# A change to a kernel

A Trainium2 kernel in raw Bass. Each change is traced through the code before it is run; then its result is given, and at the end why.

## The inputs

From the reference program:

~~~python
kernel_name = 'mk_gnn_preln_d2_gnn_r32_62fa8a'
~~~

The reference program's inputs, by name, type and shape:

~~~text
x: float32 [1250, 128]
src: int32 [20000]
dst: int32 [20000]
edge_attr_4: float32 [20000, 4]
L0_gnn_W: float32 [128, 128]
L0_gnn_b_W: float32 [128]
L0_gnn_a_src: float32 [128]
L0_gnn_a_dst: float32 [128]
L0_gnn_a_b: float32 [1]
L0_gnn_res_W: float32 [128, 128]
L0_gnn_res_b: float32 [128]
L0_gnn_Wi: float32 [384, 128]
L0_gnn_Wh_g: float32 [384, 128]
L0_gnn_bi: float32 [384]
L0_gnn_bh: float32 [384]
L1_gnn_W_edge: float32 [4, 128, 128]
L1_gnn_b_edge: float32 [4, 128]
L1_gnn_W_ih: float32 [384, 128]
L1_gnn_W_hh: float32 [384, 128]
L1_gnn_b_ih: float32 [384]
L1_gnn_b_hh: float32 [384]
~~~

## The kernel

This version passes the check below. Parts that the changes do not touch are left out, as marked.

~~~python
from contextlib import ExitStack
from collections import namedtuple
import numpy as np
import concourse.bass as bass
from concourse import mybir
ALU = mybir.AluOpType
ACT = mybir.ActivationFunctionType
AX = mybir.AxisListType
F32 = mybir.dt.float32
F16 = mybir.dt.float16
BF16 = mybir.dt.bfloat16
F8 = mybir.dt.float8e4
I32 = mybir.dt.int32
U16 = mybir.dt.uint16
P = 128
N = 1250
E = 20000
TYPES = 4
STEPS = 4
NT = -(-N // P)
NP = NT * P
LAST = N - (NT - 1) * P
ET = -(-E // P)
EFULL = E // P
EREST = E - EFULL * P
GROUP = 6
LANE_PART = 18
SIXTH = 10923
WIN = 64
NW = NP // WIN
ETP = -(-ET // GROUP) * GROUP
assert all((n * SIXTH) >> 16 == n // GROUP for n in range(2 * P))
SLOTS = NW * ETP
CELLS = NT * WIN
# ... lines 35 to 47 left out
W_GAT, W_RES, W_GI, W_GH, W_IH, W_HH, W_EDGE, NWT = 0, 1, 2, 5, 8, 11, 14, 18
B_W, A_SRC, A_DST, B_RES, B_GI, B_GH, B_IH, B_HH, B_EDGE, NB = 0, 1, 2, 3, 4, 7, 10, 13, 16, 20
def build(nc, x, src, dst, attr, W, b_W, a_src, a_dst, a_b, res_W, res_b, Wi, Wh_g, bi, bh,
          W_edge, b_edge, W_ih, W_hh, b_ih, b_hh, out):
    with ExitStack() as ctx:
        def sb(name, shape, dt):
            return ctx.enter_context(nc.sbuf_tensor(name, shape, dt))
# ... lines 55 to 58 left out
        def sems(tag, names):
            return namedtuple("Semaphores", names)(*(sem(tag + n) for n in names.split()))
        ident = sb("ident", [P, P], F32)
        diff = sb("diff", [P, P], F32)
        ones = sb("ones", [P, P], F32)
        iota = sb("iota", [P, CELLS], F16)
        lanes16 = sb("lanes16", [P, ETP], F16)
# ... lines 66 to 72 left out
        ident16 = sb("ident16", [P, P], F16)
        a_rows = sb("a_rows", [P, P], F32)
        far = sb("far", [P, 1], F32)
        store = sb("store", [P, ETP * P], BF16)
        used = [0]
        def carve(shape, dt, size):
            lo, n = used[0], size * int(np.prod(shape))
            used[0] += n
            assert used[0] <= 2 * ETP * P
# ... lines 82 to 87 left out
        attr_r = carve([2, P, TYPES], F32, 4)
        tmp_i = carve([4, 2, P], I32, 4)
        src_r = carve([2, P], I32, 4)
        dst_r = carve([2, P], I32, 4)
        best = carve([2, P], F32, 4)
        notb = carve([3, 2, P], F32, 4)
        fields_r = carve([3, 2, P], F32, 4)
        win_r = carve([2, P], F32, 4)
        used[0] = 0
        lane_hot = carve([P, ETP], BF16, 2)
        used[0] = 0
        m16 = [carve([NT, 2, TYPES * P], F16, 2) for q in range(2)]
# ... lines 100 to 103 left out
        ranks = sb("ranks", [P, 2, 2, NW], F32)
# ... lines 105 to 107 left out
        table = sb("table", [1, NW], I32)
        fields = sb("fields", [P, 3, ETP], F32)
        cell_w = sb("cell_w", [P, 2, ETP], F32)
# ... lines 111 to 114 left out
        full = digit_words[:].rearrange("p a n -> p (a n)")[:, 0:4 * TYPES * P].bitcast(F32).rearrange(
# ... lines 116 to 133 left out
        top_col = sb("top_col", [P, 1], F32)
        logit_col = sb("logit_col", [P, 1], F32)
        lmax_col = sb("lmax_col", [P, 1], F32)
        shift_col = sb("shift_col", [P, 2], F32)
        exp_a = sb("exp_a", [P, NT * P], F32)
        exp_b = sb("exp_b", [P, NT * P], F32)
        lane_no = exp_b[:, 0:P * LANE_PART // 2].bitcast(F16).rearrange("p (l k) -> p l k", l=P)
        denom = sb("denom", [P, 1], F32)
        denom_r = sb("denom_r", [P, 1], F32)
        s_dst = sb("s_dst", [P, NT], F32)
        ab_col = sb("ab_col", [P, 1], F32)
        xn = sb("xn", [P, NT, P], F32)
        hn = sb("hn", [P, NT, P], F32)
        hT = sb("hT", [P, NP], F32)
# ... lines 148 to 153 stand in the diff
        attn = sb("attn", [P, NT, P], F32)
        biasT = probT
        h1 = sb("h1", [P, NP], F32)
        edge_rows = sb("edge_rows", [P, TYPES * P], F32)
        edge_sq = sb("edge_sq", [P, TYPES], F32)
        edge_b = sb("edge_b", [P, TYPES], F32)
        edge_q = sb("edge_q", [P, 4], F32)
        edge_up = sb("edge_up", [P, 1], F32)
        edge_down = sb("edge_down", [P, 2], F32)
        squares = attn[:, 0:TYPES]
        spread = attn[:, TYPES:2 * TYPES]
        stats = sb("stats", [P, NT, 6], F32)
        mv = sb("mv", [P, NT, 2], F32)
        var_e = sb("var_e", [P, NT], F32)
# ... lines 168 to 171 left out
        sums = spare[:, 0:2 * TYPES * NP].bitcast(F32).rearrange("p (t n) -> p t n", t=TYPES)
        lane_slot = spare[:, 2 * TYPES * NP:2 * TYPES * NP + GROUP * P].bitcast(BF16).rearrange(
            "p (u l) -> p u l", u=GROUP)
        at = 2 * TYPES * NP + GROUP * P
        count32 = spare[:, at:at + 2 * NT * P].bitcast(F32)
        at += 2 * NT * P
        by_type = spare[:, at:at + 2 * (TYPES + 1) * ETP].bitcast(F32)
        total = sb("total", [P, 2], F32)
        verdict = sb("verdict", [1, 2], F32)
        general = sb("general", [1, 1], I32)
        wn = sb("wn", [P, NWT, P], F32)
        wT = sb("wT", [P, NWT, P], F32)
        brow = sb("brow", [NB, P], F32)
        bcol = sb("bcol", [P, NB], F32)
        gb = sb("gb", [P, 2, 4], F32)
        x1 = wn[:, 0:NT]
        big = ps("big", [P, 4, 512])
        small = ps("small", [P, 4, 512])
        psA, psB, psC, psD = (small[:, q] for q in range(4))
# ... lines 191 to 198 stand in the diff
        K = sems("k_", "cellw taken pair slot window evac digits conv countT absent counted excess rowmax logit "
                 "lmax shift exps larger probs probT probsb agg denom recip attn")
        G = sems("g_", "a_ps aS gates rz z uu vv n dd ee h turn")
        T = sems("t_", "ps full hi lo")
        X = sems("x_", "ps sum stats mv var rstd norm hn hT_ps hT")
        F = sems("f_", "ps out")
        V = sems("v_", "total total_ps verdict general")
        Z = sems("z_", "start weights cells slot pair window counts sums kept biased zero nodes nodes_sb taken")
        block = ctx.enter_context(nc.Block())
        def fwin(f):
            return f.rearrange("p (i d) -> p i d", i=NT)
        def there(n):
            return not isinstance(n, int) or 0 <= n < NT
        def later(n, k=1):
            return not isinstance(n, int) or n >= k
        def edge_tiles(eng, j, ahead):
            word = eng.value_load(table[0:1, j:j + 1], min_val=0, max_val=256 * (ETP + 1))
            first, tiles = eng.snap(word & 255), eng.snap(word >> 8)
            return (first, tiles, ahead), eng.snap(ahead + tiles)
        def slow_tile(s, J, t):
            return NT + (s * NT + J) * TYPES + t
        def slow_edges(n, half, k, u):
            return (n * 2 + half) * ETP + k * GROUP + u
        def cell_banks(layer, k):
            pair = k % 2 if layer == 1 else (0, 0, 0, 1, 0)[k]
            return ((big[:, 2], big[:, 3]), (psB, psC))[pair]
        def width(layer, c):
            return min(CH, N - c * CH) if layer == 1 else CH
        def nodes_bank(c):
            return big[:, c, 0:CH] if c < 2 else psA[:, 0:CH]
        @block.sync
        def _(sp):
            rest = EFULL - P
            sp.wait_ge(C.pads, 4)
            for v, t, s in ((dst, dst_r, L.dst), (src, src_r, L.src)):
                sp.dma_start(t[:, 0], v[0:P * P].rearrange("(k e) -> k e", e=P)).then_inc(s, 16)
                sp.dma_start(t[0:rest, 1], v[P * P:EFULL * P].rearrange("(k e) -> k e", e=P)).then_inc(s, 16)
                sp.dma_start(t[rest:rest + 1, 1, 0:EREST],
                             v[EFULL * P:E].rearrange("(k e) -> k e", k=1)).then_inc(s, 16)
            sp.dma_start(attr_r[:, 0], attr[0:P * P].rearrange("(k e) t -> k e t", e=P)).then_inc(L.attr, 16)
            sp.dma_start(attr_r[0:rest, 1], attr[P * P:EFULL * P].rearrange("(k e) t -> k e t", e=P)
                         ).then_inc(L.attr, 16)
            sp.dma_start(attr_r[rest:rest + 1, 1, 0:EREST],
# ... lines 242 to 247 stand in the diff
                    sp.dma_start(out[c * CH:(c + 1) * CH].rearrange("(i p) d -> p i d", p=P),
                                 xn[:, 2 * c:2 * c + 2]).then_inc(L.out, 16)
                else:
                    sp.dma_start(out[c * CH:c * CH + P], xn[:, 2 * c]).then_inc(L.out, 16)
                    sp.dma_start(out[c * CH + P:N], xn[0:LAST, 2 * c + 1]).then_inc(L.out, 16)
            sp.wait_ge(L.out, 16 * (NCH + 1))
        @block.gpsimd
        def _(pool):
            g = nc.gpsimd
            g.memset(dst_r, PAD_DST).then_inc(C.pads, 1)
            g.memset(src_r[:, 1], 0).then_inc(C.pads, 1)
            g.memset(attr_r[:, 1], 0.0).then_inc(C.pads, 1)
            g.memset(xn[:, NT - 1], 0.0).then_inc(C.pads, 1)
            kw = dict(allow_small_or_imprecise_dtypes=True)
            g.iota(diff[:], pattern=[[1, P]], base=0, channel_multiplier=-1, **kw).then_inc(C.iota, 1)
            g.iota(iota_w[:], pattern=[[1, NW]], base=0, channel_multiplier=0, **kw).then_inc(C.iota, 1)
            g.iota(base_w[:], pattern=[[CELLS, NW]], base=0, channel_multiplier=0, **kw).then_inc(C.iota, 1)
            g.iota(row_up[:], pattern=[[P, 2]], base=1, channel_multiplier=1, **kw).then_inc(C.iota, 1)
# ... lines 266 to 272 stand in the diff
            g.memset(Wh[:, :, P:P + 1], 1.0).then_inc(C.const, 1)
# ... lines 274 to 280 stand in the diff
            be = bcol[:, B_EDGE:B_EDGE + TYPES]
            g.tensor_tensor(edge_b[:], be, be, ALU.mult)
            g.tensor_scalar(edge_sq[:], edge_sq[:], 256.0, None, ALU.mult).then_inc(E1.link, 1)
            pool.wait_ge(E1.link, 1)
            g.tensor_tensor(edge_sq[:], edge_sq[:], edge_b[:], ALU.add).then_inc(E1.link, 1)
            pool.wait_ge(E1.link, 2)
            g.tensor_tensor(edge_q[:, 0:2], edge_sq[:, 0:2], edge_sq[:, 2:4], ALU.add).then_inc(E1.link, 1)
            pool.wait_ge(E1.link, 3)
            g.tensor_tensor(edge_q[:, 2:3], edge_q[:, 0:1], edge_q[:, 1:2], ALU.add).then_inc(E1.link, 1)
            pool.wait_ge(E1.link, 4)
            g.tensor_scalar(edge_q[:, 2:3], edge_q[:, 2:3], 1e-30, None, ALU.add).then_inc(E1.link, 1)
            pool.wait_ge(E1.link, 5)
            g.tensor_tensor(edge_q[:, 3:4], edge_q[:, 2:3], power[:, 0:1], ALU.pow).then_inc(E1.bound, 1)
            pool.wait_ge(E1.scale, 1)
            g.tensor_tensor(edge_b[:], be, edge_up[:, 0:1].to_broadcast([P, TYPES]), ALU.mult).then_inc(E1.bias, 1)
# ... lines 296 to 299 left out
            def slow_cells(n, J):
                pool.wait_ge(Z.window, 2 * n + 1)
                for half in range(2):
                    last = g.tensor_tensor(cell_w[:, half], fields[:, 2],
                                           base_w[:, bass.ds(2 * J + half, 1)].to_broadcast([P, ETP]), ALU.subtract)
# ... lines 305 to 309 left out
            with pool.If(flag):
# ... lines 311 to 313 left out
                    chunk_scale(NCH + c, c)
                with pool.Fori(0, STEPS) as s:
                    with pool.Fori(0, NT) as J:
                        with pool.Fori(0, TYPES) as t:
                            slow_cells(slow_tile(s, J, t), J)
        @block.scalar
        def _(act):
            a = nc.scalar
            a.dma_start(wn[:, W_GAT], W).then_inc(L.w0, 16)
            a.dma_start(brow[B_W:B_W + 1], b_W.rearrange("(a d) -> a d", a=1)).then_inc(L.bias, 16)
            a.dma_start(brow[A_SRC:A_SRC + 1], a_src.rearrange("(a d) -> a d", a=1)).then_inc(L.bias, 16)
            a.dma_start(brow[A_DST:A_DST + 1], a_dst.rearrange("(a d) -> a d", a=1)).then_inc(L.bias, 16)
            a.dma_start(brow[B_RES:B_RES + 1], res_b.rearrange("(a d) -> a d", a=1)).then_inc(L.bias, 16)
            for v, at in ((bi, B_GI), (bh, B_GH), (b_ih, B_IH), (b_hh, B_HH)):
# ... lines 328 to 341 stand in the diff
                                        scale=rstd[:, i:i + 1])
                return last
            def evac(J, half):
                act.wait_ge(K.window, 2 * J + half + 1)
                if J > 0:
                    act.wait_ge(K.digits, J)
                o = packed.rearrange("p (i d) -> p i d", i=NT)[:, :, half * WIN:(half + 1) * WIN]
                a.copy(o.rearrange("p (b i) d -> p b i d", b=2),
                       big[:, 2 * half:2 * half + 2, 0:HALF].rearrange("p b (i d) -> p b i d", d=WIN)
                       ).then_inc(K.evac, 1)
            def absences(n):
                act.wait_ge(K.countT, n + 1)
                if later(n):
                    act.wait_ge(K.exps, n)
                a.activation(absent[:], smallf[:, 0:NP], ACT.Relu, bias=far[:, 0:1], scale=-FAR).then_inc(K.absent, 1)
            def counts_out(n, total=None):
                if later(n):
                    act.wait_ge(K.probs, n)
                a.activation(count[:], smallf[:, 0:NP], ACT.Copy, accum_out=total).then_inc(K.counted, 1)
            def excesses(n):
# ... lines 362 to 364 left out
                a.activation(excess[:], count[:], ACT.Relu, bias=few[:, 0:1],
                             accum_out=excess_sum[:, n:n + 1]).then_inc(K.excess, 1)
            def exponentials(n):
# ... lines 368 to 370 left out
                a.activation(exp_a[:], masked[:], ACT.Exp, bias=shift_col[:, 0:1])
                a.activation(exp_b[:], masked[:], ACT.Exp, bias=shift_col[:, 1:2], scale=SLOPE).then_inc(K.exps, 1)
            def probs_out(n):
# ... lines 374 to 376 left out
                a.copy(probT[:], smallf[:, 0:NP]).then_inc(K.probsb, 1)
            def attn_out(n, J):
                act.wait_ge(K.recip, n + 1)
                a.activation(attn[:, bass.ds(J, 1)].rearrange("p a d -> p (a d)"), psD[:, 0:P], ACT.Copy,
                             scale=denom_r[:, 0:1]).then_inc(K.attn, 1)
            def turn(J):
                if there(J - 1):
                    evac(J - 1, 1)
                if there(J - 3):
                    probs_out(J - 3)
                if there(J - 4):
                    attn_out(J - 4, J - 4)
                if there(J - 2):
                    exponentials(J - 2)
                if there(J):
                    evac(J, 0)
                if there(J - 1):
                    absences(J - 1)
                    counts_out(J - 1, count_sum[:, J - 1:J])
                    excesses(J - 1)
            act.wait_ge(S0.w_T, 1)
# ... lines 398 to 406 stand in the diff
            act.wait_ge(L.ab, 16)
            a.copy(w_gat[:, P:P + 1], proj[:, 1:2])
            a.activation(dst_bias[:], proj[:, 3:4], ACT.Identity, bias=ab_col[:, 0:1])
            a.activation(a_rows[:], ones[:], ACT.Copy, scale=proj[:, 0:1]).then_inc(S0.folded, 1)
            for k in range(3):
                act.wait_ge(S0.w_T, 2 + k)
                a.copy(wT[:, 2 + 4 * k:6 + 4 * k], big[:, k].rearrange("p (m o) -> p m o", o=P)).then_inc(S0.w_sb, 1)
            act.wait_ge(S0.norm, 1)
            layernorm_relu(range(NT)).then_inc(S0.hn, 1)
            act.wait_ge(S0.h_T, 1)
            a.copy(hT[:], smallf[:, 0:NP]).then_inc(S0.h_sb, 1)
            act.wait_ge(S0.Wh_ps, 1)
            act.wait_ge(S0.folded, 1)
            tiles3 = small[:, 0:3, 0:3 * (P + 1)].rearrange("p b (i o) -> p b i o", o=P + 1)
            a.copy(Wh[:, 0:9, 0:P].rearrange("p (b i) o -> p b i o", b=3), tiles3[:, :, :, 0:P])
            a.copy(Wh[:, 9, 0:P], psD[:, 0:P]).then_inc(S0.Wh, 1)
            a.activation(s_dst[:, 0:9].rearrange("p (b i) -> p b i", b=3), tiles3[:, :, :, P], ACT.Identity,
                         bias=dst_bias[:, 0:1])
            a.activation(s_dst[:, 9:10], psD[:, P:P + 1], ACT.Identity, bias=dst_bias[:, 0:1]).then_inc(S0.s_dst, 1)
            act.wait_ge(L.w6, 16)
            for t in range(TYPES):
                last = a.activation(squares[:, t], wn[:, W_EDGE + t], ACT.Square, accum_out=edge_sq[:, t:t + 1])
# ... lines 429 to 431 left out
            a.activation(s_rows[:], smallf[:, 0:NP], ACT.Identity, bias=proj[:, 2:3]).then_inc(S0.s_rows, 1)
            turn(1)
            act.wait_ge(E1.scale, 1)
            a.activation(wn[:, W_EDGE:NWT], wn[:, W_EDGE:NWT], ACT.Copy, scale=edge_up[:, 0:1]).then_inc(E1.wide, 1)
            act.wait_ge(E1.bias, 1)
            for t in range(TYPES):
                last = a.activation(spread[:, t], ident[:], ACT.Copy, scale=edge_b[:, t:t + 1])
            last.then_inc(E1.spread, 1)
            act.wait_ge(E1.w_T, 1)
            a.copy(wT[:, W_EDGE:NWT], psD.rearrange("p (t o) -> p t o", o=P)).then_inc(E1.w_sb, 1)
            turn(2)
            act.wait_ge(E1.rows_ps, 1)
            a.copy(edge_rows[:], psD).then_inc(E1.rows, 1)
            for J in range(3, NT):
                turn(J)
            def attention_in(g, c):
# ... lines 448 to 450 left out
                a.activation(aS[:, g % 2], big[:, c % 2, 0:CH], ACT.Identity,
                             bias=bcol[:, B_RES:B_RES + 1]).then_inc(G.aS, 1)
            def cell_gates(layer, g, q, k, w, first=False):
# ... lines 454 to 457 left out
                a.activation(rz[:, q, 0, 0:w], bank_rz[:, 0:w], ACT.Tanh, bias=gb[:, layer, 0:1], scale=0.5)
                a.activation(hnb[:, q, 0:w], bank_n[:, CH:CH + w], ACT.Identity, bias=gb[:, layer, 3:4],
                             scale=0.5).then_inc(G.rz, 1)
                a.activation(rz[:, q, 1, 0:w], bank_rz[:, CH:CH + w], ACT.Tanh, bias=gb[:, layer, 1:2],
                             scale=0.5).then_inc(G.z, 1)
# ... lines 463 to 471 left out
            def second_norm(y, c):
                act.wait_ge(X.norm, y + 1)
                for i in (2 * c, 2 * c + 1):
                    last = a.activation(hn[:, i], x1[:, i], ACT.Relu, bias=nmr[:, i:i + 1], scale=rstd[:, i:i + 1])
                last.then_inc(X.hn, 1)
            def second_h(y, c):
                act.wait_ge(X.hT_ps, y + 1)
                a.copy(h1[:, c * CH:(c + 1) * CH], big[:, c % 2, 0:CH]).then_inc(X.hT, 1)
            def split_hi(s, i):
                act.wait_ge(T.full, NT * s + i + 1)
                a.copy(m16[s % 2][:, i, 0], full[:, i % 2]).then_inc(T.hi, 1)
# ... lines 483 to 530 left out
            def slow_counts(n):
                act.wait_ge(Z.window, 2 * n + 3)
                o = count32.rearrange("p (i d) -> p i d", i=NT)
                for half in range(2):
                    last = a.copy(o[:, :, half * WIN:(half + 1) * WIN].rearrange("p (b i) d -> p b i d", b=2),
                                  big[:, 2 * half:2 * half + 2, 0:HALF].rearrange("p b (i d) -> p b i d", d=WIN))
# ... lines 537 to 545 left out
            def slow_step(s, parity):
                with act.Fori(0, NT) as J:
                    with act.Fori(0, TYPES) as t:
# ... lines 549 to 552 left out
                        a.copy(o[:, bass.ds(t * NP + J * P, P)], psB[:, 0:P]).then_inc(Z.kept, 1)
# ... lines 554 to 558 left out
                a.copy(hn[:], bigf[:, 0:NP].rearrange("p (i d) -> p i d", d=P)).then_inc(Z.nodes_sb, 1)
# ... lines 560 to 583 left out
        def _(dve):
            v = nc.vector
            n = [0]
            def link(ins):
                n[0] += 1
                ins.then_inc(S0.chain, 1)
                dve.wait_ge(S0.chain, n[0])
            dve.wait_ge(C.iota, 6)
            v.tensor_scalar(ident[:], diff[:], 0.0, None, ALU.is_equal).then_inc(C.ident, 1)
            v.tensor_scalar(ident16[:], diff[:], 0.0, UNIT, ALU.is_equal, ALU.mult).then_inc(C.ident16, 1)
            v.memset(far[:], FAR).then_inc(C.free, 1)
            dve.wait_ge(L.dst, 48)
            v.tensor_scalar(tmp_i[:, 0], dst_r, 6, None, ALU.logical_shift_right)
            link(v.tensor_scalar(tmp_i[:, 1], dst_r, WIN - 1, None, ALU.bitwise_and))
            link(v.tensor_copy(win_r, tmp_i[:, 0]))
            v.tensor_reduce(win_lo[:], win_r, AX.X, ALU.min)
            link(v.tensor_reduce(win_hi[:], win_r, AX.X, ALU.max))
            wcast = iota_w[:].unsqueeze(1).to_broadcast([P, 2, NW])
            v.tensor_tensor(below[:], wcast, win_lo[:].unsqueeze(2).to_broadcast([P, 2, NW]), ALU.is_ge)
            link(v.tensor_tensor(above[:], wcast, win_hi[:].unsqueeze(2).to_broadcast([P, 2, NW]), ALU.is_le))
            link(v.tensor_tensor(below[:], below[:], above[:], ALU.mult))
            v.tensor_tensor(ranks[:, :, 0], below[:], row_up[:].unsqueeze(2).to_broadcast([P, 2, NW]), ALU.mult)
            v.tensor_tensor(ranks[:, :, 1], below[:], row_down[:].unsqueeze(2).to_broadcast([P, 2, NW]),
                            ALU.mult).then_inc(S0.ranks, 1)
# ... lines 608 to 614 stand in the diff
            v.tensor_reduce(best40[:], psA[0:2 * NW, 0:2 * P], AX.X, ALU.max).then_inc(S0.best, 1)
            dve.wait_ge(L.attr, 48)
            link(v.tensor_reduce(best, attr_r, AX.X, ALU.max))
            for t in range(3):
                last = v.tensor_tensor(notb[:, t], attr_r[:, :, :, t], best, ALU.is_lt)
            link(last)
            link(v.tensor_tensor(notb[:, 1], notb[:, 1], notb[:, 0], ALU.mult))
            link(v.tensor_tensor(notb[:, 2], notb[:, 2], notb[:, 1], ALU.mult))
            link(v.tensor_scalar(fields_r[:, 1], notb[:, 0], float(BASE - 1), 1.0, ALU.mult, ALU.add))
            link(v.scalar_tensor_tensor(fields_r[:, 1], notb[:, 1], float(BASE ** 2 - BASE), fields_r[:, 1],
                                        ALU.mult, ALU.add))
            v.scalar_tensor_tensor(fields_r[:, 1], notb[:, 2], float(BASE ** 3 - BASE ** 2), fields_r[:, 1],
                                   ALU.mult, ALU.add).then_inc(S0.rows, 1)
            dve.wait_ge(L.x, 32)
            for i in range(NT):
                last = v.bn_stats(stats[:, i], xn[:, i])
            link(last)
            for i in range(NT):
                last = v.bn_aggr(mv[:, i], stats[:, i])
            last.then_inc(S0.stats, 1)
            def edge_scales():
                dve.wait_ge(E1.bound, 1)
                up, down = edge_up[:].bitcast(I32), edge_down[:, 0:1].bitcast(I32)
                link(v.tensor_scalar(edge_up[:], edge_q[:, 3:4], ROOM, None, ALU.mult))
                link(v.tensor_scalar(up, up, 23, 23, ALU.logical_shift_right, ALU.logical_shift_left))
                v.tensor_scalar(down, up, -1.0, float(263 << 23), ALU.mult, ALU.add).then_inc(E1.scale, 1)
            def window_cells(j, half):
                if j >= 2:
                    dve.wait_ge(K.pair, ends[j - 2])
                v.tensor_scalar(cell_w[:, half], fields[:, 2], -float(CELLS * j), None, ALU.add).then_inc(K.cellw, 1)
# ... lines 645 to 651 stand in the diff
            link(v.tensor_tensor(rg_f[:, 1], up, rg_f[:, 0], ALU.subtract))
            link(v.tensor_scalar(rg_i[:, 0], rg_f[:, 1], GROUP - 1.0, float(SIXTH), ALU.add, ALU.mult))
            link(v.tensor_scalar(rg_i[:, 1], rg_i[:, 0], 16, None, ALU.logical_shift_right))
            link(v.tensor_scalar(rg_f[:, 1], rg_i[:, 1], 1.0, 256.0 * GROUP, ALU.max, ALU.mult))
            v.tensor_tensor(table[:], rg_f[:, 1], rg_f[:, 0], ALU.add).then_inc(S0.table, 1)
            dve.wait_ge(S0.fields, 2)
            window_cells(0, 0)
# ... lines 659 to 664 stand in the diff
                                       lane_no[:], ALU.is_equal)
            last.then_inc(S0.lanes, 1)
            def gate_biases():
                dve.wait_ge(S0.bias_sb, 1)
                for l, (gi, gh) in enumerate(((B_GI, B_GH), (B_IH, B_HH))):
                    link(v.tensor_tensor(gb[:, l, 0:2], bcol[:, gi:gi + 2], bcol[:, gh:gh + 2], ALU.add))
                    v.tensor_scalar(gb[:, l, 0:2], gb[:, l, 0:2], 0.5, None, ALU.mult)
                    v.tensor_copy(gb[:, l, 2:3], bcol[:, gi + 2:gi + 3])
                    link(v.tensor_scalar(gb[:, l, 3:4], bcol[:, gh + 2:gh + 3], 0.5, None, ALU.mult))
            def one_hots(j, half, tiles_of):
                first, tiles, ahead = tiles_of
                dve.wait_ge(K.cellw, j + 1)
                dve.sem_inc(K.taken, 1)
                with dve.Fori(0, tiles, GROUP) as k:
                    tile = nc.s_assert_within(first + k, 0, ETP - GROUP, skip_runtime_bounds_check_because=
                                              "first is a tile of edges, and the groups from it on end within ETP")
                    before = dve.snap(ahead + k)
                    for u in range(0, GROUP, 2):
                        dve.wait_ge(K.slot, before + u + 2)
                        for slot in (u, u + 1):
                            last = v.tensor_scalar(cell_hot[:, slot], iota[:],
                                                   cell_w[:, half, bass.ds(tile + slot, 1)],
                                                   fields[:, 1, bass.ds(tile + slot, 1)],
# ... lines 688 to 724 left out
            def reciprocals(n):
                dve.wait_ge(K.agg, n + 1)
                v.tensor_scalar(denom[:], psD[:, P:P + 1], 1e-30, None, ALU.max).then_inc(K.denom, 1)
# ... lines 728 to 753 left out
            dve.wait_ge(S0.table, 1)
# ... lines 755 to 821 left out
            def features_in(s, i):
# ... lines 823 to 826 left out
                v.tensor_tensor(full[:, i % 2], big[:, i % 2], edge_rows[:], ALU.add).then_inc(T.full, 1)
# ... lines 828 to 885 left out
            def slow_hots(n, kind):
                dve.wait_ge(Z.cells, n + 1)
                dve.sem_inc(Z.taken, 1)
                for half in range(2):
                    with dve.Fori(0, ETP // GROUP) as k:
                        for u in range(GROUP):
                            dve.wait_ge(Z.slot, slow_edges(n, half, k, u) + 1)
                            v.tensor_scalar(cell_hot[:, u], iota[:], cell_w[:, half, bass.ds(GROUP * k + u, 1)],
                                            by_type[:, bass.ds(kind * ETP + GROUP * k + u, 1)],
                                            ALU.is_equal, ALU.mult)
                            v.tensor_scalar(lane_slot[:, u], iota[:, 0:P],
                                            fields[:, 0, bass.ds(GROUP * k + u, 1)], None,
                                            ALU.is_equal).then_inc(Z.pair, 1)
            def outputs(c):
                dve.wait_ge(F.ps, c + 1)
                v.tensor_tensor(xn[:, 2 * c:2 * c + 2], x1[:, 2 * c:2 * c + 2],
                                big[:, c % 2, 0:CH].rearrange("p (i d) -> p i d", d=P), ALU.add).then_inc(F.out, 1)
            def messages_in(c, g):
# ... lines 904 to 906 left out
                v.tensor_scalar(aS[:, g % 2, 0:w], (psA, psD)[g % 2][:, 0:w], edge_down[:, 0:1], None,
# ... lines 908 to 960 left out
            def slow_step(s, parity):
# ... lines 962 to 965 left out
                with dve.Fori(0, NT) as J:
                    with dve.Fori(0, TYPES) as t:
# ... lines 968 to 971 left out
                        v.scalar_tensor_tensor(biasT[:, bass.ts(J, P)], psB[:, P:2 * P],
                                               bcol[:, bass.ds(B_EDGE + t, 1)], biasT[:, bass.ts(J, P)],
                                               ALU.mult, ALU.add).then_inc(Z.biased, 1)
                dve.wait_ge(Z.biased, NT * TYPES * (s + 1) + 1)
# ... lines 976 to 982 left out
            with dve.If(flag):
                dve.wait_ge(Z.start, 1)
                for t in range(TYPES):
                    v.tensor_scalar(by_type[:, t * ETP:(t + 1) * ETP], fields[:, 1], float(BASE ** t), None,
                                    ALU.is_equal)
                v.tensor_scalar(edge_down[:, 1:2], edge_down[:, 0:1], 1.0 / UNIT, None, ALU.mult)
                v.memset(by_type[:, TYPES * ETP:], 1.0).then_inc(Z.weights, 1)
                dve.wait_ge(Z.weights, 1)
                with dve.Fori(0, NT) as J:
                    slow_hots(J, TYPES)
# ... lines 993 to 1003 left out
                    slow_step(s + 1, 1)
                for c in range(NCH):
                    outputs(c)
            with dve.If(1 - flag):
                for s in range(STEPS):
                    step(s)
        @block.tensor
        def _(pe):
            t_ = nc.tensor
            mm = t_.matmul
            pe.wait_ge(C.ident, 1)
            pe.wait_ge(S0.ranks, 1)
            for b in range(2):
# ... lines 1017 to 1029 stand in the diff
                    yield lo, min(NP, lo + 512)
            pe.wait_ge(L.bias, 16 * 9)
            pe.wait_ge(L.w0, 16)
            pe.wait_ge(L.w1, 16)
            for m in range(2):
                t_.transpose(psA[:, m * P:(m + 1) * P], wn[:, m], ident[:])
            t_.transpose(psA[:, 2 * P:2 * P + NB], brow[:], ident[0:NB, 0:NB]).then_inc(S0.w_T, 1)
            for s in (L.w2, L.w3, L.w4, L.w5):
                pe.wait_ge(s, 16)
            for k in range(3):
                for m in range(4):
                    last = t_.transpose(big[:, k, m * P:(m + 1) * P], wn[:, 2 + 4 * k + m], ident[:])
                last.then_inc(S0.w_T, 1)
            pe.wait_ge(S0.bias_sb, 1)
            pe.wait_ge(S0.b_cols, 1)
            mm(psA[:, 0:2], wn[:, W_GAT], bcol[:, A_SRC:A_DST + 1], start=True, stop=True, skip_group_check=True)
            mm(psA[:, 2:4], b_cols[:], bcol[:, A_SRC:A_DST + 1], start=True, stop=True,
               skip_group_check=True).then_inc(S0.proj_ps, 1)
            pe.wait_ge(S0.table, 1)
            pe.wait_ge(S0.fields, 2)
            pe.wait_ge(S0.proj, 1)
            pe.wait_ge(S0.hn, 1)
            for i in range(NT):
                last = t_.transpose(smallf[:, i * P:(i + 1) * P], hn[:, i], ident[:])
# ... lines 1054 to 1063 stand in the diff
                pe.wait_ge(S0.s_dst, 1)
                for lo, hi in spans():
                    last = mm(smallf[:, lo:hi], a_rows[:], hT[:, lo:hi], start=True, stop=True)
                last.then_inc(S0.s_ps, 1)
            def window(j, half, tiles_of):
                if later(j, 2):
                    pe.wait_ge(K.evac, j - 1)
                for b in range(2):
                    mm(big[:, 2 * half + b, 0:HALF], zero16[:, 0:P], zero16[:], start=True, stop=False,
                       skip_group_check=True)
                first, tiles, ahead = tiles_of
                with pe.Fori(0, tiles, GROUP) as k:
                    tile = nc.s_assert_within(first + k, 0, ETP - GROUP, skip_runtime_bounds_check_because=
                                              "first is a tile of edges, and the groups from it on end within ETP")
                    before = pe.snap(ahead + k)
                    for u in range(0, GROUP, 2):
                        pe.wait_ge(K.pair, before + u + 2)
                        for slot in (u, u + 1):
                            for b in range(2):
                                last = mm(big[:, 2 * half + b, 0:HALF],
                                          lane_hot[:, :, bass.ds(tile + slot, 1)].rearrange("p l a -> p (l a)"),
                                          cell_hot[:, slot, b * HALF:(b + 1) * HALF],
                                          start=False, stop=False, skip_group_check=True)
                        last.then_inc(K.slot, 2)
                for b in range(2):
                    last = mm(big[:, 2 * half + b, 0:2], zero16[:, 0:P], zero16[:, 0:2], start=False, stop=True,
                              skip_group_check=True)
                last.then_inc(K.window, 1)
            def count_turn(n):
# ... lines 1093 to 1097 left out
                for i in range(NT):
                    for b in range(2):
                        last = mm(smallf[:, i * P:(i + 1) * P], pair_f8[:, i, :, b], ident16[:], start=(b == 0),
                                  stop=(b == 1), skip_group_check=True)
                last.then_inc(K.countT, 1)
            def prob_turn(n, counted):
# ... lines 1104 to 1106 left out
                for i in range(NT):
                    last = t_.transpose(smallf[:, i * P:(i + 1) * P], exp_a[:, i * P:(i + 1) * P], ident[:])
                last.then_inc(K.probT, 1)
            def aggregate(n):
# ... lines 1111 to 1113 left out
                for i in range(NT):
                    last = mm(psD[:, 0:P + 1], probT[:, i * P:(i + 1) * P], Wh[:, i], start=(i == 0),
                              stop=(i == NT - 1), skip_group_check=True)
                last.then_inc(K.agg, 1)
            def edge_weights():
                pe.wait_ge(E1.wide, 1)
                for t in range(TYPES):
                    last = t_.transpose(psD[:, t * P:(t + 1) * P], wn[:, W_EDGE + t], ident[:])
                last.then_inc(E1.w_T, 1)
            def edge_biases():
                pe.wait_ge(E1.w_sb, 1)
                pe.wait_ge(E1.spread, 1)
                mm(psD, ones[:], spread.rearrange("p t o -> p (t o)"), start=True, stop=True).then_inc(E1.rows_ps, 1)
# ... lines 1127 to 1144 left out
            pe.wait_ge(C.ident16, 1)
            pe.wait_ge(S0.w_sb, 4)
            pe.sem_inc(K.slot, GROUP)
            for J in range(NT):
# ... lines 1149 to 1151 left out
                if J == 2:
                    edge_biases()
                    pe.wait_ge(E1.rows, 1)
            def gates_h(layer, g, c, k):
                h = (hT, h1)[layer][:, c * CH:c * CH + width(layer, c)]
                wh, w = (W_GH, W_HH)[layer], width(layer, c)
                bank_rz, bank_n = cell_banks(layer, k)
                mm(bank_n[:, CH:CH + w], wT[:, wh + 2], h, start=True, stop=True, skip_group_check=True)
                mm(bank_rz[:, 0:w], wT[:, wh], h, start=True, stop=False, skip_group_check=True)
                mm(bank_rz[:, CH:CH + w], wT[:, wh + 1], h, start=False, stop=False, skip_group_check=True)
            def gates_x(layer, g, c, k, q):
                wx, w = (W_GI, W_IH)[layer], width(layer, c)
# ... lines 1164 to 1166 left out
                mm(bank_rz[:, 0:w], wT[:, wx], a, start=False, stop=True, skip_group_check=True)
                mm(bank_n[:, 0:w], wT[:, wx + 2], a, start=True, stop=True, skip_group_check=True)
                mm(bank_rz[:, CH:CH + w], wT[:, wx + 1], a, start=False, stop=True,
                   skip_group_check=True).then_inc(G.gates, 1)
# ... lines 1171 to 1173 left out
            def residual(c, attended):
                pe.wait_ge(K.attn, attended)
                mm(big[:, c % 2, 0:CH], wT[:, W_RES], hT[:, c * CH:(c + 1) * CH], start=True, stop=False,
                   skip_group_check=True)
                for i in range(2):
                    last = mm(big[:, c % 2, i * P:(i + 1) * P], attn[:, 2 * c + i], ident[:], start=False, stop=(i == 1),
                              skip_group_check=True)
                last.then_inc(G.a_ps, 1)
            def nodes_turn(g, c):
                pe.wait_ge(G.h, g + 1)
                for i in range(2):
                    last = t_.transpose(nodes_bank(c)[:, i * P:(i + 1) * P],
                                        h1[:, c * CH + i * P:c * CH + (i + 1) * P], ident[:])
                last.then_inc(X.ps, 1)
            def hidden_turn(y, c):
                pe.wait_ge(X.hn, y + 1)
                for i in range(2):
                    last = t_.transpose(big[:, c % 2, i * P:(i + 1) * P], hn[:, 2 * c + i], ident[:])
                last.then_inc(X.hT_ps, 1)
            def features(s, i):
# ... lines 1194 to 1198 left out
                mm(big[:, i % 2], h1[:, i * P:(i + 1) * P], wT[:, W_EDGE:NWT].rearrange("p t o -> p (t o)"),
                   start=True, stop=True).then_inc(T.ps, 1)
            def gather(s, c, tiles):
# ... lines 1202 to 1204 left out
                for i in tiles:
                    pe.wait_ge(T.lo, NT * s + i + 1)
                    for part in range(2):
                        for t in range(TYPES):
                            last = mm((psA, psD)[g % 2][:, 0:w], m16[s % 2][:, i, part, t * P:(t + 1) * P],
                                      A8[:, t % 2, i, c * CH:c * CH + w, t // 2],
                                      start=(i == 0 and part == 0 and t == 0),
                                      stop=(i == NT - 1 and part == 1 and t == TYPES - 1), skip_group_check=True)
# ... lines 1213 to 1246 left out
            mm(psA[:, 0:2], ones[:], total[:], start=True, stop=True,
               skip_group_check=True).then_inc(V.total_ps, 1)
# ... lines 1249 to 1282 left out
            def slow_window(n):
                for half in range(2):
                    pe.wait_ge(Z.counts, n + 1)
                    for b in range(2):
                        mm(big[:, 2 * half + b, 0:HALF], zero16[:, 0:P], zero16[:], start=True, stop=False,
                           skip_group_check=True)
                    with pe.Fori(0, ETP // GROUP) as k:
                        for u in range(GROUP):
                            pe.wait_ge(Z.pair, slow_edges(n, half, k, u) + 1)
                            for b in range(2):
                                last = mm(big[:, 2 * half + b, 0:HALF], lane_slot[:, u],
                                          cell_hot[:, u, b * HALF:(b + 1) * HALF],
                                          start=False, stop=False, skip_group_check=True)
                            last.then_inc(Z.slot, 1)
                    for b in range(2):
                        last = mm(big[:, 2 * half + b, 0:HALF], zero16[:, 0:P], zero16[:], start=False,
                                  stop=True, skip_group_check=True)
                    last.then_inc(Z.window, 1)
            def slow_count_turn(n, J):
                pe.wait_ge(Z.counts, J + 2)
                pe.wait_ge(K.probsb, n)
                for i in range(NT):
                    last = t_.transpose(smallf[:, i * P:(i + 1) * P], count32[:, i * P:(i + 1) * P], ident[:])
                last.then_inc(K.countT, 1)
            def out_turn(c, g):
                pe.wait_ge(G.h, g + 1)
                for i in range(2):
                    last = t_.transpose(big[:, c % 2, i * P:(i + 1) * P],
                                        h1[:, c * CH + i * P:c * CH + (i + 1) * P], ident[:])
# ... lines 1312 to 1357 left out
            def slow_step(s, parity):
                with pe.Fori(0, NT) as J:
                    with pe.Fori(0, TYPES) as t:
# ... lines 1361 to 1364 left out
                        for i in range(NT):
                            mm(psB[:, 0:P], hn[:, i], count32[:, i * P:(i + 1) * P], start=(i == 0),
                               stop=(i == NT - 1))
                        for i in range(NT):
                            last = mm(psB[:, P:2 * P], ones[:], count32[:, i * P:(i + 1) * P],
                                      start=(i == 0), stop=(i == NT - 1), skip_group_check=True)
                        last.then_inc(Z.sums, 1)
                pe.wait_ge(Z.kept, NT * TYPES * (s + 1))
                pe.wait_ge(Z.biased, NT * TYPES * (s + 1) + 1)
                for c in range(NCH):
# ... lines 1375 to 1377 left out
                    for t in range(TYPES):
                        last = mm(psA[:, 0:CH], wT[:, W_EDGE + t], sums[:, t, c * CH:(c + 1) * CH], start=(t == 0),
                                  stop=(t == TYPES - 1))
# ... lines 1381 to 1383 left out
                for i in range(NT):
                    last = t_.transpose(bigf[:, i * P:(i + 1) * P], h1[:, i * P:(i + 1) * P], ident[:])
# ... lines 1386 to 1388 left out
            def slow_gates(layer, g, c, k, q):
                wx, wh = ((W_GI, W_GH), (W_IH, W_HH))[layer]
# ... lines 1391 to 1393 left out
                kw = dict(skip_group_check=True)
                mm(nh, wT[:, wh + 2], h, start=True, stop=True, **kw)
                mm(r, wT[:, wh], h, start=True, stop=False, **kw)
                mm(z, wT[:, wh + 1], h, start=False, stop=False, **kw)
                pe.wait_ge(G.aS, g + 1)
                mm(nx, wT[:, wx + 2], aS[:, q], start=True, stop=True, **kw)
                mm(r, wT[:, wx], aS[:, q], start=False, stop=True, **kw)
                mm(z, wT[:, wx + 1], aS[:, q], start=False, stop=True, **kw).then_inc(G.gates, 1)
            pe.wait_ge(V.general, 1)
            flag = pe.value_load(general[0:1, 0:1], min_val=0, max_val=1)
            with pe.If(flag):
                pe.wait_ge(T.lo, NT)
                mm(psA[:, 0:2], zero16[:, 0:P], zero16[:, 0:2], start=True, stop=True,
                   skip_group_check=True).then_inc(Z.start, 1)
# ... lines 1408 to 1428 left out
                pe.wait_ge(Z.biased, NT * TYPES * STEPS + 1)
# ... lines 1430 to 1453 left out
~~~

## The check

Each version is built for the chip and then run in the instruction-level simulator with its race detector on. The run must end, and the outputs must be finite and agree with the reference within bounds. A version can fail by a data race, a semaphore race, a deadlock, NaN or inf, wrong values, a read of memory that it has not written, or a refusal by the build. The simulator fills memory that was never written with NaN and refuses most reads of bytes that still belong to an earlier tile. The race detector takes semaphore waits and drains, with what follows from them, as order. Queue order serves between TensorE's matmuls and transposes, except in the row-tile case below; on another engine it does not order a compute instruction's write after an earlier compute instruction's read, whatever the distance. It also counts as data races, when nothing orders them, two engines on one PSUM bank and 32-partition quadrant, reads included; two matmuls from different row tiles of one tiling mode into one bank and quadrant; and two Pool instructions in which different Q7 cores both read or both write the same 16 partitions, the cores being counted from each operand's start partition. A wait on an engine's compute instruction covers its earlier compute instructions. Most reads of SBUF or PSUM bytes last written under another tensor's name are refused, padding included.

## Change 1, to the kernel above

~~~diff
--- before.py
+++ after.py
@@ -148,6 +148,7 @@
         probT = sb("probT", [P, NP], F32)
         w_gat = sb("w_gat", [P, P + 1], F32)
         b_cols = sb("b_cols", [P, P], F32)
+        b_diag = sb("b_diag", [P, P], F32)
         proj = sb("proj", [P, 4], F32)
         dst_bias = sb("dst_bias", [P, 1], F32)
         Wh = sb("Wh", [P, NT, P + 1], F32)
@@ -191,8 +192,8 @@
         smallf = small[:].rearrange("p b c -> p (b c)")
         bigf = big[:].rearrange("p b c -> p (b c)")
         L = sems("ld_", "attr src dst x w0 w1 w2 w3 w4 w5 w6 bias ab out")
-        C = sems("c_", "iota pads const ident ident16 free")
-        S0 = sems("s0_", "chain rows ranks ranks_T best best_T table fields_T fields "
+        C = sems("c_", "iota pads const ident ident16 free lane_no")
+        S0 = sems("s0_", "chain lane_rows lanes_T lanes16 rows ranks ranks_T best best_T table fields_T fields b_diag "
                   "w_T w_sb bias_sb hn stats var rstd norm lanes "
                   "h_T h_sb b_cols proj_ps proj folded Wh_ps Wh s_ps s_rows s_dst")
         E1 = sems("e_", "sq link bound scale bias wide w_T w_sb spread rows_ps rows")
@@ -242,6 +243,9 @@
                          attr[EFULL * P:E].rearrange("(k e) t -> k e t", k=1)).then_inc(L.attr, 16)
             sp.dma_start(xn[:, 0:NT - 1], x[0:(NT - 1) * P].rearrange("(i p) d -> p i d", p=P)).then_inc(L.x, 16)
             sp.dma_start(xn[0:LAST, NT - 1], x[(NT - 1) * P:N]).then_inc(L.x, 16)
+            for v, at, s in ((W_ih, W_IH, L.w4), (W_hh, W_HH, L.w5)):
+                sp.dma_start(wn[:, at:at + 3], v.rearrange("(g o) d -> o g d", o=P)).then_inc(s, 16)
+            sp.dma_start(wn[:, W_EDGE:W_EDGE + TYPES], W_edge.rearrange("t o d -> o t d")).then_inc(L.w6, 16)
             for c in range(NCH):
                 sp.wait_ge(F.out, c + 1)
                 if c < NCH - 1:
@@ -266,7 +270,6 @@
             g.iota(row_down[:], pattern=[[-P, 2]], base=2 * P, channel_multiplier=-1, **kw).then_inc(C.iota, 1)
             g.iota(iota[:], pattern=[[1, CELLS]], base=0, channel_multiplier=0, **kw).then_inc(C.iota, 1)
             g.memset(zero16[:], 0.0).then_inc(C.const, 1)
-            g.iota(lane_no, pattern=[[1, P], [0, LANE_PART]], base=0, channel_multiplier=0, **kw).then_inc(C.const, 1)
             g.memset(power[:], -0.5).then_inc(C.const, 1)
             g.memset(few[:], 1.0 - BASE).then_inc(C.const, 1)
             g.memset(ones[:], 1.0).then_inc(C.const, 1)
@@ -274,7 +277,7 @@
             def norm_scale():
                 pool.wait_ge(S0.var, 1)
                 g.tensor_tensor(rstd[:], var_e[:], power[:], ALU.pow).then_inc(S0.rstd, 1)
-            pool.wait_ge(C.const, 6)
+            pool.wait_ge(C.const, 5)
             norm_scale()
             pool.wait_ge(S0.bias_sb, 1)
             pool.wait_ge(E1.sq, 1)
@@ -328,14 +331,17 @@
                 a.dma_start(brow[at:at + 3], v.rearrange("(a d) -> a d", d=P)).then_inc(L.bias, 16)
             a.dma_start(ab_col[:], a_b.rearrange("(a b) -> a b", a=1).to_broadcast([P, 1])).then_inc(L.ab, 16)
             a.dma_start(wn[:, W_RES], res_W).then_inc(L.w1, 16)
-            for v, at, s in ((Wi, W_GI, L.w2), (Wh_g, W_GH, L.w3), (W_ih, W_IH, L.w4), (W_hh, W_HH, L.w5)):
+            a.dma_start(brow[B_EDGE:B_EDGE + TYPES], b_edge).then_inc(L.bias, 16)
+            for v, at, s in ((Wi, W_GI, L.w2), (Wh_g, W_GH, L.w3)):
                 a.dma_start(wn[:, at:at + 3], v.rearrange("(g o) d -> o g d", o=P)).then_inc(s, 16)
-            a.dma_start(wn[:, W_EDGE:W_EDGE + TYPES], W_edge.rearrange("t o d -> o t d")).then_inc(L.w6, 16)
-            a.dma_start(brow[B_EDGE:B_EDGE + TYPES], b_edge).then_inc(L.bias, 16)
+            act.wait_ge(C.iota, 6)
+            a.copy(lane_no, iota[:, 0:P].unsqueeze(2).to_broadcast([P, P, LANE_PART])).then_inc(C.lane_no, 1)
+            act.wait_ge(S0.lanes_T, 1)
+            a.copy(lanes16[:], big[:, 3, 0:ETP]).then_inc(S0.lanes16, 1)
+            a.copy(fields[:, 0], big[:, 3, 0:ETP])
             act.wait_ge(S0.fields_T, 1)
-            a.copy(fields[:, 0:2], psC.rearrange("p (f k) -> p f k", f=2)[:, :, 0:ETP]).then_inc(S0.fields, 1)
-            a.copy(lanes16[:], psC[:, 0:ETP])
             a.copy(fields[:, 2], psD[:, 0:ETP]).then_inc(S0.fields, 1)
+            a.copy(fields[:, 1], psC[:, 0:ETP]).then_inc(S0.fields, 1)
             def layernorm_relu(tiles):
                 for i in tiles:
                     last = a.activation(hn[:, i], xn[:, i], ACT.Relu, bias=nmr[:, i:i + 1],
@@ -398,9 +404,11 @@
             a.copy(w_gat[:, 0:P], psA[:, 0:P])
             a.copy(wT[:, W_RES], psA[:, P:2 * P]).then_inc(S0.w_sb, 1)
             a.copy(bcol[:], psA[:, 2 * P:2 * P + NB]).then_inc(S0.bias_sb, 1)
-            act.wait_ge(C.const, 6)
+            act.wait_ge(C.const, 5)
             act.wait_ge(S0.bias_sb, 1)
             a.activation(b_cols[:], ones[:], ACT.Copy, scale=bcol[:, B_W:B_W + 1]).then_inc(S0.b_cols, 1)
+            act.wait_ge(C.ident, 1)
+            a.activation(b_diag[:], ident[:], ACT.Copy, scale=bcol[:, B_W:B_W + 1]).then_inc(S0.b_diag, 1)
             act.wait_ge(S0.proj_ps, 1)
             a.copy(proj[:], psA[:, 0:4]).then_inc(S0.proj, 1)
             act.wait_ge(S0.proj, 1)
@@ -608,7 +616,7 @@
             dve.wait_ge(L.src, 48)
             v.tensor_scalar(tmp_i[:, 2], src_r, 7, 6, ALU.logical_shift_right, ALU.logical_shift_left)
             link(v.tensor_scalar(tmp_i[:, 3], src_r, P - 1, None, ALU.bitwise_and))
-            v.tensor_copy(fields_r[:, 0], tmp_i[:, 3])
+            v.tensor_copy(fields_r[:, 0], tmp_i[:, 3]).then_inc(S0.lane_rows, 1)
             link(v.tensor_tensor(tmp_i[:, 1], tmp_i[:, 1], tmp_i[:, 2], ALU.bitwise_or))
             v.scalar_tensor_tensor(fields_r[:, 2], win_r, float(CELLS), tmp_i[:, 1], ALU.mult, ALU.add)
             dve.wait_ge(S0.ranks_T, 1)
@@ -645,7 +653,7 @@
             dve.wait_ge(S0.stats, 1)
             v.tensor_scalar(var_e[:], mv[:, :, 1], EPS, None, ALU.add).then_inc(S0.var, 1)
             dve.wait_ge(S0.best_T, 1)
-            dve.wait_ge(C.const, 6)
+            dve.wait_ge(C.const, 5)
             up, down = psB[0:1, 0:NW], psB[0:1, NW:2 * NW]
             link(v.tensor_scalar(rg_f[:, 1], down, -1.0, 2.0 * P, ALU.mult, ALU.add))
             link(v.tensor_tensor(rg_f[:, 0], rg_f[:, 1], up, ALU.min))
@@ -659,6 +667,8 @@
             window_cells(1, 1)
             dve.wait_ge(S0.rstd, 1)
             v.scalar_tensor_tensor(nmr[:], mv[:, :, 0], -1.0, rstd[:], ALU.mult, ALU.mult).then_inc(S0.norm, 1)
+            dve.wait_ge(S0.lanes16, 1)
+            dve.wait_ge(C.lane_no, 1)
             for k in range(0, ETP, LANE_PART):
                 last = v.tensor_tensor(lane_hot[:, :, k:k + LANE_PART],
                                        lanes16[:, k:k + LANE_PART].unsqueeze(1).to_broadcast([P, P, LANE_PART]),
@@ -1017,13 +1027,17 @@
                 last = t_.transpose(psA[0:2 * NW, b * P:(b + 1) * P],
                                     ranks[:, b].rearrange("p u w -> p (u w)"), ident[:])
             last.then_inc(S0.ranks_T, 1)
+            pe.wait_ge(S0.lane_rows, 1)
+            for b in range(2):
+                last = t_.transpose(big[:, 3, b * P:(b + 1) * P], fields_r[:, 0, b], ident[:])
+            last.then_inc(S0.lanes_T, 1)
             pe.wait_ge(S0.best, 1)
             t_.transpose(psB[0:1, 0:2 * NW], best40[:], ident[0:2 * NW, 0:2 * NW]).then_inc(S0.best_T, 1)
             pe.wait_ge(S0.rows, 1)
-            for f in range(3):
-                for b in range(2):
-                    o = (psC, psC, psD)[f][:, (f % 2) * 2 * P + b * P:(f % 2) * 2 * P + (b + 1) * P]
-                    last = t_.transpose(o, fields_r[:, f, b], ident[:])
+            for b in range(2):
+                t_.transpose(psD[:, b * P:(b + 1) * P], fields_r[:, 2, b], ident[:])
+            for b in range(2):
+                last = t_.transpose(psC[:, b * P:(b + 1) * P], fields_r[:, 1, b], ident[:])
             last.then_inc(S0.fields_T, 1)
             def spans():
                 for lo in range(0, NP, 512):
@@ -1054,10 +1068,11 @@
             last.then_inc(S0.h_T, 1)
             pe.wait_ge(S0.h_sb, 1)
             pe.wait_ge(S0.folded, 1)
+            pe.wait_ge(S0.b_diag, 1)
             for i in range(NT):
                 o = small[:, i // 3, i % 3 * (P + 1):(i % 3 + 1) * (P + 1)]
                 mm(o, hT[:, i * P:(i + 1) * P], w_gat[:], start=True, stop=False, skip_group_check=True)
-                last = mm(o[:, 0:P], ones[0:1, :], brow[B_W:B_W + 1], start=False, stop=True, skip_group_check=True)
+                last = mm(o[:, 0:P], ones[:], b_diag[:], start=False, stop=True, skip_group_check=True)
             last.then_inc(S0.Wh_ps, 1)
             def score_rows():
                 pe.wait_ge(S0.Wh, 1)
~~~

### Trace

1. Hunks in order.
- New SBUF tensor `b_diag` [P, P] F32; new semaphores `C.lane_no`, `S0.lane_rows`, `lanes_T`, `lanes16`, `b_diag`.
- SP takes over the loads of W_ih, W_hh and W_edge (L.w4, w5, w6).
- Pool loses the `lane_no` iota; the three printed `C.const` waits drop from 6 to 5.
- ACT issues `b_edge` earlier, builds `lane_no` from `iota`, copies `lanes16` and `fields[:, 0]` from `big[:, 3]`, then `fields[:, 2]` from psD and `fields[:, 1]` from psC.
- ACT writes `b_diag`.
- DVE increments `S0.lane_rows` and waits on `S0.lanes16` and `C.lane_no`.
- PE transposes field 0 into `big[:, 3]`, field 2 into psD, field 1 into psC.
- The bias matmul uses `ones[:]` and `b_diag[:]`.

2. Space: `b_diag` adds 512 bytes per partition. The total cannot be formed, since several allocations are left out. Five semaphores are added against the 256 on the core, of which some are reserved.

3. `C.const`: the remaining increments are `zero16`, `power`, `few`, `ones` and `Wh[:, :, P:P + 1]`, five in all. The waits on Pool, ACT and DVE ask for 5, the full count, so each is met by the last memset only. Any further `C.const` wait would lie in left-out lines.

4. Moved DMAs. L.w4, w5 and w6 each still get one DMA of +16. `pe.wait_ge(s, 16)` for w2 to w5 and `act.wait_ge(L.w6, 16)` guard the readers of `wn`. SP issues them after `C.pads` reaches 4 and before its first `F.out` wait, so no cycle forms. L.bias gets 4 + 4 + 1 = 9 DMAs, matching `pe.wait_ge(L.bias, 16 * 9)`.

5. `lane_no`. Six iotas increment `C.iota`, the last one writing `iota`, and `act.wait_ge(C.iota, 6)` precedes the copy. The source `iota[:, 0:P]` broadcast to [128, 128, 18] gives value l at (l, k), the same as the removed pattern `[[1, P], [0, LANE_PART]]`. The destination is 2304 F16 elements in `exp_b[:, 0:1152]`, SBUF to SBUF on ScalarE, under the name `exp_b`. DVE reads it after `dve.wait_ge(C.lane_no, 1)`. The later ACT write of `exp_b` in `exponentials` follows PE windows that consume `lane_hot`, the product of those DVE reads; the waits in `exponentials` themselves are left out.

6. Field 0 through `big[:, 3]`. ET = 157, ETP = 162. The transposes for b = 0, 1 fill columns 0:128 and 128:256; ACT reads 0:162, all written. PE waits on `S0.lane_rows`, attached to the DVE copy that writes `fields_r[:, 0]`. ACT waits on `S0.lanes_T`. Who writes bank 3 next? The weight transposes use `big[:, k]` for k = 0, 1, 2 only. `window` with half = 1 writes banks 2 and 3, after `pe.wait_ge(S0.fields, 2)`, whose increments sit on ACT copies later than both reads of `big[:, 3]`. The check counts a wait on a compute instruction as covering the engine's earlier compute instructions, so bank 3 is free by then.

7. Field 2 into psD. `v.scalar_tensor_tensor(fields_r[:, 2], ...)` carries no increment, but `S0.best` and `S0.rows` come from later DVE instructions and PE waits on both first. `fields_r[:, 1]` is finished by the instruction that increments `S0.rows`. psD and psC columns 0:256 are written, 0:162 read after `act.wait_ge(S0.fields_T, 1)`. The new layout puts field 1 at psC columns 0:256, and ACT reads `psC[:, 0:ETP]`, which agrees.

8. `S0.fields` still receives two increments; DVE and PE both wait for 2. That second increment covers the un-signalled copy into `fields[:, 0]`. `lanes16` no longer trails an increment of `S0.fields`; it has its own semaphore, awaited before the `lane_hot` loop.

9. Does `lane_hot` overwrite `fields_r` while PE still reads it? Both are carved from `store`, in series that each start at offset 0, and their bytes overlap. DVE writes `lane_hot` after `dve.wait_ge(S0.fields, 2)`, which follows ACT's wait on `S0.fields_T`, raised by the last field transpose. All six reads of `fields_r` are earlier PE instructions, so the write comes after them.

10. Deadlock? DVE raises `ranks`, then `lane_rows`, then waits on `ranks_T`. PE waits `ranks`, raises `ranks_T`, waits `lane_rows`, raises `lanes_T`, waits `best`. ACT waits `C.iota`, `lanes_T`, `fields_T`. No engine waits on something that needs its own later instruction. PE's wait on `S0.b_diag` comes late, and ACT raises it needing only `C.ident`, `S0.bias_sb` and `C.const`.

11. Bank conflicts early on: DVE reads psA (`best40`) while PE writes `big[:, 3]`, a different bank; DVE reads psB while ACT reads psC, psD or `big[:, 3]`, again different banks. The weight transposes into psA follow `pe.wait_ge(S0.best, 1)`, which has not moved relative to them.

12. `b_diag` = `ident` scaled per partition by `bcol[:, B_W]`, so entry (k, n) is b_W[k] where k = n and 0 elsewhere. `bcol` is written by ACT and awaited by `act.wait_ge(S0.bias_sb, 1)`; `ident` by the new `act.wait_ge(C.ident, 1)`. Then out[m, n] = sum over k of 1 × b_diag[k, n] = b_W[n], the value the one-row matmul gave. `ones` is ordered through ACT's `C.const` wait, which precedes the `b_diag` increment. Both operands are F32 [128, 128] from partition 0, the same full-array tile as the matmul beside it, so no second row tile enters the bank.

13. Written-bits in the loop. i = 0: bank 0, columns 0:129, `start=True`, then the bias adds on 0:128. i = 1: columns 129:258; its `start=True` clears the bits of bank 0 but, as the Trainium skill's page "PSUM — Partial Sum Buffer" states, not the data, and group 0 is already finished. i = 5: bank 1, columns 258:387. i = 9: bank 3, columns 0:129, after `pe.wait_ge(S0.fields, 2)` has freed psC and psD. Each bias matmul finds its bits set by the matmul just before it and adds.

14. Weighing. No certain fault turned up: counts match, each new read has a written source and a wait, and the values are unchanged. What remains open is SBUF room for 512 more bytes and any `C.const` wait in omitted lines, neither decidable from printed code. The riskiest new access is ACT's un-signalled read of `big[:, 3]` into `fields[:, 0]` against PE's later window write to that bank, closed by `pe.wait_ge(S0.fields, 2)`. The forecast is a pass.

Verdict before the run: it passes the check (chance of passing: 85 in 100).

### Result

The version passed the check. It also gave the right result on a Trainium2 chip.

## Why change 1 passed

A near version failed with a data race:

~~~text
PsumBankConflict: PSUM bank conflict (core 0): PE WRITE(small) and the earlier Activation READ(small) both use PSUM bank 6, partitions 0-31, and nothing orders them: the earlier instruction is Activation instruction #17 and engine PE is only synchronized with Activation instructions through #0.
Prior Instruction I-240 : ACT TensorCopy out=[dt.float32@fields_set:[[486, 128], [1, 162]]] in=[dt.float32@small_set+1024:[[2048, 128], [1, 162]]] 
[cut]
~~~

From that version to this one:

~~~diff
--- before.py
+++ after.py
@@ -338,9 +338,9 @@
             a.copy(lane_no, iota[:, 0:P].unsqueeze(2).to_broadcast([P, P, LANE_PART])).then_inc(C.lane_no, 1)
             act.wait_ge(S0.lanes_T, 1)
-            a.copy(lanes16[:], psC[:, 0:ETP]).then_inc(S0.lanes16, 1)
-            a.copy(fields[:, 0], psC[:, 0:ETP])
+            a.copy(lanes16[:], big[:, 3, 0:ETP]).then_inc(S0.lanes16, 1)
+            a.copy(fields[:, 0], big[:, 3, 0:ETP])
             act.wait_ge(S0.fields_T, 1)
             a.copy(fields[:, 2], psD[:, 0:ETP]).then_inc(S0.fields, 1)
-            a.copy(fields[:, 1], psC[:, 2 * P:2 * P + ETP]).then_inc(S0.fields, 1)
+            a.copy(fields[:, 1], psC[:, 0:ETP]).then_inc(S0.fields, 1)
             def layernorm_relu(tiles):
                 for i in tiles:
@@ -1030,5 +1030,5 @@
             pe.wait_ge(S0.lane_rows, 1)
             for b in range(2):
-                last = t_.transpose(psC[:, b * P:(b + 1) * P], fields_r[:, 0, b], ident[:])
+                last = t_.transpose(big[:, 3, b * P:(b + 1) * P], fields_r[:, 0, b], ident[:])
             last.then_inc(S0.lanes_T, 1)
             pe.wait_ge(S0.best, 1)
@@ -1038,5 +1038,5 @@
                 t_.transpose(psD[:, b * P:(b + 1) * P], fields_r[:, 2, b], ident[:])
             for b in range(2):
-                last = t_.transpose(psC[:, 2 * P + b * P:2 * P + (b + 1) * P], fields_r[:, 1, b], ident[:])
+                last = t_.transpose(psC[:, b * P:(b + 1) * P], fields_r[:, 1, b], ident[:])
             last.then_inc(S0.fields_T, 1)
             def spans():
~~~

The weak spot is which PSUM bank holds field 0. The change raises `S0.lanes_T` early, so ACT reads field 0 while PE goes on to transpose fields 2 and 1. Between them PE waits only on `S0.best` and `S0.rows`, both raised by DVE, so nothing orders those transposes against ACT's reads.

The near version kept field 0 in psC and wrote field 1 into the same bank at `psC[:, 2 * P + b * P:2 * P + (b + 1) * P]`. The message names ACT's copy into `fields` from `small_set+1024`, which is psC (2 × 512), over 162 columns. The line of the PE write is cut, but the message has PE synchronized with ACT only through instruction #0, and the field 1 transposes are the only PE writes into psC between `S0.lanes_T` and `pe.wait_ge(S0.bias_sb, 1)`, the first PE wait on an ACT compute instruction. Disjoint columns do not help: the Trainium skill's page "PSUM — Partial Sum Buffer" states that two engines on one bank and quadrant at the same time collide at any addresses, and the check counts it as a race.

The passing version transposes field 0 into `big[:, 3, b * P:(b + 1) * P]`, a bank that none of those transposes writes. ACT reads psC only after `act.wait_ge(S0.fields_T, 1)`, and PE's next printed write to `big[:, 3]` follows `pe.wait_ge(S0.fields, 2)`. In the original kernel ACT read psC only after all six transposes, which protected the shared bank.

The trace in hindsight. Step 6 decided it: `big[:, 3]` has no printed PE writer until `pe.wait_ge(S0.fields, 2)`, with step 7 covering psC and psD. One clause of step 10 is false: before it raises `S0.b_diag`, ACT must also pass its earlier waits on `C.iota`, `S0.lanes_T`, `S0.fields_T` and `S0.w_T`. PE raises the last three before it waits on `S0.b_diag`, so the conclusion of no deadlock stands. Step 11 compared DVE's banks with PE's and ACT's, but did not state the pair that broke the near version, ACT's field 0 reads against PE's field 1 transposes; step 6 covers it by listing the bank's writers. Steps 2, 3 and 5 rested on left-out lines. The result settles them: the 512 bytes fit, no hidden `C.const` wait blocks, and no race on `exp_b` was reported.

To carry over. When a group of PE transposes is split so that ScalarE reads the first results early, check that every later PE write before the next PE wait that covers those reads lands in another PSUM bank or quadrant; other columns of the same bank and quadrant still conflict.
